# A change to a kernel

A Trainium2 kernel in raw Bass. Each change is traced through the code before it is run; then its result is given, and at the end why.

## The inputs

From the reference program:

~~~python
kernel_name = 'mk_flamingo_gated_d2_seqx_r8_9fe5d6'
~~~

The reference program's inputs, by name, type and shape:

~~~text
x: float32 [16, 64, 256]
ctx_512: float32 [16, 64, 64]
g_xattn: float32 [2]
g_ffn: float32 [2]
L0_xattn_Wq: float32 [2048, 256]
L0_xattn_w_kc_q: float32 [16, 128, 192]
L0_xattn_w_kc_kv: float32 [16, 128, 64]
L0_xattn_W_qr: float32 [16, 192, 64]
L0_xattn_W_kr: float32 [16, 64, 64]
L0_xattn_Wo: float32 [256, 2048]
L0_ffn_router_gate: float32 [8, 256]
L0_ffn_expert_gate_up: float32 [8, 256, 256]
L0_ffn_expert_down: float32 [8, 128, 256]
L1_xattn_Wq: float32 [2048, 256]
L1_xattn_w_kc_q: float32 [16, 128, 192]
L1_xattn_w_kc_kv: float32 [16, 128, 64]
L1_xattn_W_qr: float32 [16, 192, 64]
L1_xattn_W_kr: float32 [16, 64, 64]
L1_xattn_Wo: float32 [256, 2048]
L1_ffn_Wr: float32 [16, 256]
L1_ffn_bias: float32 [16]
L1_ffn_Wg: float32 [16, 256, 128]
L1_ffn_Wu: float32 [16, 256, 128]
L1_ffn_Wd: float32 [16, 128, 256]
L1_ffn_sWg: float32 [256, 128]
L1_ffn_sWu: float32 [256, 128]
L1_ffn_sWd: float32 [128, 256]
~~~

## The kernel

This version passes the check below. Parts that the changes do not touch are left out, as marked.

~~~python
from contextlib import ExitStack
import numpy as np
import concourse.bass as bass
from concourse import mybir
P = 128
NB, S, DM = 16, 64, 256
L, DC = 64, 64
H, K, DQ, R = 16, 128, 192, 64
HP = H // 2
TOK = NB * S
NT = TOK // P
NCH = DM // P
HALF = 512
E0, E1 = 8, 16
INTER = 128
EPS_LN, EPS_TOPK = 1e-5, 1e-9
RSQRT_GUESS = 0x5F3759DF
NEWTON_OPS = 12
BIG = 4.0
F32 = mybir.dt.float32
F32R = mybir.dt.float32r
I32 = mybir.dt.int32
ALU = mybir.AluOpType
ACT = mybir.ActivationFunctionType
AX = mybir.AxisListType.X
QH = DQ // 2
GU = 4 * INTER
PACKF = GU + DM
# ... lines 29 to 32 left out
def build(nc, x, kvT, kvTrot, kv, cosT, sinT, cosR, sinR, cosQ, sinQ, attn0, attn1, ffn0, ffn1,
          router0, router1, bias1, gates, ident_d, iota_d, out):
    with ExitStack() as ctx:
        def sb(name, shape, dt=F32):
            return ctx.enter_context(nc.sbuf_tensor(name, shape, dt))
        def split(name, shape):
            return [sb(f"{name}_{part}", shape, F32R) for part in ("hi", "lo")]
        def sem(name):
            return ctx.enter_context(nc.semaphore(name))
        X = sb("X", [P, NT, DM])
        xn = sb("xn", [P, NT, DM])
        xnT = sb("xnT", [P, NCH, TOK])
        xs = split("xs", [P, NCH, TOK])
        ident = sb("ident", [P, P])
        kbd = sb("kbd", [P, NB, 2 * L])
        vbd = sb("vbd", [P, NB, 2 * DC])
        W = [sb(f"W{u}", [P, max(PACK0, PACK1)]) for u in range(2)]
        WF = [sb(f"WF{u}", [P, PACKF]) for u in range(2)]
        stats = sb("stats", [P, NT, 6])
        meanvar = sb("meanvar", [P, NT, 2])
        rstd, varep, newton = sb("rstd", [P, NT]), sb("varep", [P, NT]), sb("newton", [P, NT])
        gate = sb("gate", [P, 4])
        tgate = sb("tgate", [P, 4])
        wr = [sb("wr0", [P, NCH, E0]), sb("wr1", [P, NCH, E1])]
        bias_s = sb("bias_s", [P, E1])
        iota = sb("iota", [P, E1])
        coef = sb("coef", [P, NT, E1 + 1])
        rt = [sb(f"rt{n}", [P, NT, E1]) for n in range(4)]
        rs = [sb(f"rs{n}", [P, NT]) for n in range(5)]
        cosT_s, sinT_s = sb("cosT_s", [P, L]), sb("sinT_s", [P, L])
        cosR_s, sinR_s = sb("cosR_s", [P, DC]), sb("sinR_s", [P, DC])
        cosQ_s, sinQ_s = sb("cosQ_s", [P, 3, S]), sb("sinQ_s", [P, 3, S])
        A = split("A", [P, NCH, 2 * DQ])
        qc = sb("qc", [P, 2, TOK])
        qs = sb("qs", [P, 2, TOK])
        qb = sb("qb", [P, 2, TOK])
        G = sb("G", [P, TOK])
        probs = sb("probs", [P, NT, 2, L])
        rowmax = sb("rowmax", [P, NT, 2])
        rowsum = sb("rowsum", [P, NT, 2])
        rowrec = sb("rowrec", [P, NT, 2])
        PT = sb("PT", [P, HP, TOK])
        N_sb = sb("N_sb", [P, HP, DM])
        Wp = sb("Wp", [P, 3, 2 * DC])
        T1 = sb("T1", [P, 2 * DC])
        M = split("M", [P, NCH, 2 * DC])
        kvT_s, kvTrot_s, kv_s = qc[:, 0, :], qc[:, 1, :], qs[:, 0, :]
        ropeA, ropeB = qb[:, 0, :], qb[:, 1, :]
        WG = [split(f"WG{u}", [P, GU]) for u in range(2)]
        WD = [split(f"WD{u}", [P, DM]) for u in range(2)]
        silu = sb("silu", [P, 2, HALF])
        hid = sb("hid", [P, 2, HALF])
        hT = [split(f"hT{u}", [P, TOK]) for u in range(2)]
        psum = [ctx.enter_context(nc.psum_tensor(f"ps{n}", [P, HALF], F32)) for n in range(8)]
        x_loaded = [sem(f"x_loaded{k}") for k in range(2)]
        const_loaded, kv_loaded, ident_loaded = sem("const_loaded"), sem("kv_loaded"), sem("ident_loaded")
        gate_ready, zeros_ready = sem("gate_ready"), sem("zeros_ready")
        kv_step, kv_ready = sem("kv_step"), sem("kv_ready")
# ... lines 91 to 101 left out
        class AttnSems:
            def __init__(s, n):
# ... lines 104 to 106 left out
                s.wp, s.wp_ev = sem(p + "wp"), sem(p + "wp_ev")
                s.t1, s.t1_ev = sem(p + "t1"), sem(p + "t1_ev")
                s.m, s.m_hi, s.m_ev = sem(p + "m"), sem(p + "m_hi"), sem(p + "m_ev")
                s.n, s.n_ev = sem(p + "n"), sem(p + "n_ev")
                s.q, s.q_ev = sem(p + "q"), sem(p + "q_ev")
                s.g, s.g_ev = sem(p + "g"), sem(p + "g_ev")
                s.s = sem(p + "s")
                s.max, s.sub = sem(p + "max"), sem(p + "sub")
                s.exp, s.sum = sem(p + "exp"), sem(p + "sum")
                s.rec, s.p = sem(p + "rec"), sem(p + "p")
                s.t, s.t_ev = sem(p + "t"), sem(p + "t_ev")
                s.c, s.c_ev = sem(p + "c"), sem(p + "c_ev")
                s.o, s.x = sem(p + "o"), sem(p + "x")
        class FfnSems:
            def __init__(s, n):
# ... lines 122 to 124 left out
                s.dhi, s.wd = sem(p + "dhi"), sem(p + "wd")
                s.logits, s.route, s.rexp = sem(p + "logits"), sem(p + "route"), sem(p + "rexp")
                s.gu = sem(p + "gu")
                s.silu, s.hid = sem(p + "silu"), sem(p + "hid")
                s.hhi, s.h = sem(p + "hhi"), sem(p + "h")
                s.d, s.x = sem(p + "d"), sem(p + "x")
        ln = [LnSems(n) for n in range(4)]
        at = [AttnSems(n) for n in range(2)]
        ff = [FfnSems(n) for n in range(2)]
        EXPERTS = [E0, E1 + 1]
        @block.sync
        def _(sp):
            def row(a, n):
                return a[bass.ds(n, 1)].rearrange("a p c -> (a p) c")
            xv = x.rearrange("(t p) d -> p t d", p=P)
            for k in range(2):
                sp.dma_start(X[:, 4 * k:4 * k + 4, :], xv[:, 4 * k:4 * k + 4, :]).then_inc(x_loaded[k], 16)
            sp.dma_start(ident[:], ident_d).then_inc(ident_loaded, 16)
            sp.dma_start(W[0][:, 0:PACK0], attn0[0]).then_inc(at[0].w[0], 16)
            for dst, src in ((kvT_s, kvT), (kvTrot_s, kvTrot), (kv_s, kv), (cosT_s[:], cosT),
                             (sinT_s[:], sinT), (cosR_s[:], cosR), (sinR_s[:], sinR)):
                sp.dma_start(dst, src).then_inc(kv_loaded, 16)
            for dst, src in ((cosQ_s[:], cosQ), (sinQ_s[:], sinQ), (gate[:], gates), (bias_s[:], bias1),
                             (iota[:], iota_d), (wr[0][:], router0), (wr[1][:], router1)):
                sp.dma_start(dst, src).then_inc(const_loaded, 16)
            sp.dma_start(W[1][:, 0:PACK0], attn0[1]).then_inc(at[0].w[1], 16)
            for u in range(2):
                sp.dma_start(WF[u][:], ffn0[u]).then_inc(ff[0].w[u], 16)
            with sp.Fori(0, HP // 2 - 1) as j:
                for u in range(2):
# ... lines 155 to 170 left out
            with sp.Fori(0, (EXPERTS[1] - 3) // 2) as j:
                for u in range(2):
                    sp.wait_ge(ff[1].wd, 2 * j + u + 1)
                    sp.dma_start(WF[u][:], row(ffn1, 2 * j + 2 + u)).then_inc(ff[1].w[u], 16)
            sp.wait_ge(ff[1].wd, EXPERTS[1] - 2)
            sp.dma_start(WF[0][:], ffn1[EXPERTS[1] - 1]).then_inc(ff[1].w[0], 16)
            ov = out.rearrange("(t p) d -> p t d", p=P)
            for t in range(NT):
                sp.wait_ge(ff[1].x, NT * (EXPERTS[1] - 1) + t + 1)
                sp.dma_start(ov[:, t, :], X[:, t, :]).then_inc(out_written, 16)
            sp.wait_ge(out_written, 16 * NT)
        @block.gpsimd
        def _(pool):
            nc.gpsimd.memset(vbd[:], 0.0).then_inc(zeros_ready, 1)
            nc.gpsimd.memset(kbd[:], 0.0).then_inc(zeros_ready, 1)
            nc.gpsimd.memset(coef[:], 1.0).then_inc(zeros_ready, 1)
            def normalise(s):
                with pool.Fori(0, HP) as i:
                    for h in range(2):
                        pool.wait_ge(s.rec, 2 * i + h + 1)
                        part = probs[:, 4 * h:4 * h + 4]
                        nc.gpsimd.tensor_tensor(
                            part, part, rowrec[:, 4 * h:4 * h + 4, :].unsqueeze(3).to_broadcast([P, 4, 2, L]),
                            ALU.mult).then_inc(s.p, 1)
            def split_weights(n):
                s = ff[n]
                def gate_up(e, u):
                    pool.wait_ge(s.ghi, e + 1)
                    nc.gpsimd.tensor_tensor(WG[u][1][:], WF[u][:, 0:GU], WG[u][0][:].bitcast(F32),
                                            ALU.subtract).then_inc(s.wg, 1)
                def down(e, u):
                    pool.wait_ge(s.dhi, e + 1)
                    nc.gpsimd.tensor_tensor(WD[u][1][:], WF[u][:, GU:PACKF], WD[u][0][:].bitcast(F32),
                                            ALU.subtract).then_inc(s.wd, 1)
# ... lines 205 to 214 left out
                    gate_up(e, e % 2)
                    down(e - 1, (e - 1) % 2)
                down(EXPERTS[n] - 1, (EXPERTS[n] - 1) % 2)
            normalise(at[0])
            split_weights(0)
            normalise(at[1])
            split_weights(1)
        @block.tensor
        def _(pe):
            def product(dst, lhs, rhs, start=True, stop=True):
                nc.tensor.matmul(dst, lhs[0], rhs[0], start=start, stop=False)
                nc.tensor.matmul(dst, lhs[0], rhs[1], start=False, stop=False)
                return nc.tensor.matmul(dst, lhs[1], rhs[0], start=False, stop=stop)
            def cut(parts, *index):
                return [part[index] for part in parts]
            def transpose_tiles(n, g, banks):
                for b in range(2):
                    for k in range(2):
# ... lines 233 to 251 left out
            def scores(s, i):
                for h in range(2):
# ... lines 254 to 260 left out
                    last.then_inc(s.s, 1)
            def transposes(s, i, banks):
                for h in range(2):
                    pe.wait_ge(s.p, 2 * i + h + 1)
                    for t in range(4):
                        last = nc.tensor.transpose(psum[banks[h]][:, t * P:(t + 1) * P],
                                                   probs[:, 4 * h + t].rearrange("p a l -> p (a l)"), ident[:])
                    last.then_inc(s.t, 1)
            def context_and_output(s):
                pe.wait_ge(s.t_ev, 2 * HP)
                for b in range(NB):
                    if b >= 8:
                        pe.wait_ge(s.c_ev, b - 7)
                    nc.tensor.matmul(psum[b % 8][:, :], vbd[:, b, :], PT[:, :, b * S:(b + 1) * S],
                                     start=True, stop=True).then_inc(s.c, 1)
                pe.wait_ge(s.n_ev, HP)
                for t in range(NT):
                    pe.wait_ge(s.c_ev, max(2 * t + 2, t + 9))
                    for p in range(HP):
                        last = nc.tensor.matmul(psum[t][:, 0:DM], PT[:, p, t * P:(t + 1) * P], N_sb[:, p, :],
                                                start=(p == 0), stop=(p == HP - 1))
                    last.then_inc(s.o, 1)
            def attention0():
                s = at[0]
# ... lines 285 to 301 left out
                def body(i, u, count, first=False, final=False):
# ... lines 303 to 333 left out
                                                        start=(k == 0), stop=(k == 2))
                        last.then_inc(s.g, 1)
                    if first:
                        pe.wait_ge(kv_ready, 2)
                    else:
                        pe.wait_ge(s.t_ev, 2 * i)
                    scores(s, i)
                pe.wait_ge(s.w[0], 16)
# ... lines 342 to 344 left out
                    body(2 * j + 1, 1, j + 1)
                    body(2 * j + 2, 0, j + 2)
                body(HP - 1, 1, HP // 2, final=True)
                transposes(s, HP - 1, (6, 7))
                context_and_output(s)
            def attention1():
                s = at[1]
# ... lines 352 to 371 left out
                def body(i, u, count, first=False, final=False):
# ... lines 373 to 396 left out
                    if not final:
                        pe.wait_ge(s.t1_ev, i + 2)
                        m(W[1 - u])
                    if not first:
                        pe.wait_ge(s.t_ev, 2 * i)
                body(0, 0, 1, first=True)
                with pe.Fori(0, HP // 2 - 1) as j:
                    body(2 * j + 1, 1, j + 1)
                    body(2 * j + 2, 0, j + 2)
                body(HP - 1, 1, HP // 2, final=True)
                transposes(s, HP - 1, (0, 1))
                context_and_output(s)
            def first_score_weights():
                s = at[1]
# ... lines 411 to 445 left out
                def down(i, u, first=False):
                    pe.wait_ge(s.wd, i + 1)
                    for t in range(NT):
                        if t % 4 == 0:
                            pe.wait_ge(s.h, 2 * i + t // 4 + 1)
                        if t % 2 == 0 and not first:
                            pe.wait_ge(s.x, NT * (i - 1) + t + 2)
                        last = product(psum[4 + t // 2][:, (t % 2) * DM:(t % 2 + 1) * DM],
                                       cut(hT[u], slice(None), slice(t * P, (t + 1) * P)), cut(WD[u], slice(None)))
                        if t % 2:
                            last.then_inc(s.d, 1)
# ... lines 457 to 493 left out
        def _(act):
            def copy(dst, src):
                return nc.scalar.activation(dst, src, ACT.Copy)
            def transposed_tiles(n, g, banks):
                for b in range(2):
# ... lines 499 to 501 left out
                    if n % 2:
                        copy(xnT[:, :, tk], src)
                    copy(xs[0][:, :, tk], src).then_inc(ln[n].hi, 1)
            def exps(s, i, h):
                act.wait_ge(s.sub, 2 * i + h + 1)
                part = probs[:, 4 * h:4 * h + 4]
                nc.scalar.activation(part, part, ACT.Exp).then_inc(s.exp, 1)
            def queries(s, i):
                for h in range(2):
                    act.wait_ge(s.g, 2 * i + h + 1)
                    copy(G[:, h * HALF:(h + 1) * HALF], psum[4 + h][:]).then_inc(s.g_ev, 1)
            def transposed(s, i, banks):
                for h in range(2):
                    act.wait_ge(s.t, 2 * i + h + 1)
                    copy(PT[:, bass.ds(i, 1), h * HALF:(h + 1) * HALF].rearrange("p a t -> p (a t)"),
                         psum[banks[h]][:]).then_inc(s.t_ev, 1)
            def out_weights(s, i, bank):
                act.wait_ge(s.n, i + 1)
                copy(N_sb[:, bass.ds(i, 1), :].rearrange("p a t -> p (a t)"), psum[bank][:, 0:DM]).then_inc(s.n_ev, 1)
            def score_weights(s, i, bank, rows, sets):
                act.wait_ge(s.wp, i + 1)
                copy(Wp[0:rows, 0:sets, :],
                     psum[bank][0:rows, 0:sets * P].rearrange("p (c d) -> p c d", c=sets)).then_inc(s.wp_ev, 1)
            def context(s):
                for b in range(NB):
                    act.wait_ge(s.c, b + 1)
                    copy(PT[:, :, b * S:(b + 1) * S],
                         psum[b % 8][:].rearrange("p (h s) -> p h s", h=HP)).then_inc(s.c_ev, 1)
            def gate_up_upper(n, e, u, count):
                act.wait_ge(ff[n].w[u], 16 * count)
                copy(WG[u][0][:], WF[u][:, 0:GU]).then_inc(ff[n].ghi, 1)
            def down_upper(n, u):
                copy(WD[u][0][:], WF[u][:, GU:PACKF]).then_inc(ff[n].dhi, 1)
            def first_experts(n):
                for e in range(2):
                    gate_up_upper(n, e, e, 1)
                    down_upper(n, e)
            def attention0():
                s = at[0]
                def query_weights(i):
                    for c in range(NCH):
                        act.wait_ge(s.a, 2 * i + c + 1)
                        copy(A[0][:, c, :], psum[c][:, 0:2 * DQ]).then_inc(s.a_hi, 1)
                def body(i, first=False, final=False):
                    if not first:
                        exps(s, i - 1, 0)
                        exps(s, i - 1, 1)
                        transposed(s, i - 1, (6, 7))
                    if not final:
                        query_weights(i + 1)
                    score_weights(s, i, 3, P, 3)
                    out_weights(s, i, 2)
                    queries(s, i)
                query_weights(0)
                transposed_tiles(0, 1, (6, 7))
                body(0, first=True)
                with act.Fori(1, HP - 1) as i:
                    body(i)
                first_experts(0)
                body(HP - 1, final=True)
                exps(s, HP - 1, 0)
                exps(s, HP - 1, 1)
                transposed(s, HP - 1, (6, 7))
                context(s)
            def t1_and_m(i, which):
                s = at[1]
                if which == 0:
                    act.wait_ge(s.t1, i + 1)
                    copy(T1[:], psum[3][:, 0:2 * DC]).then_inc(s.t1_ev, 1)
                else:
                    act.wait_ge(s.m, i + 1)
                    copy(M[0][:], psum[3][:, 0:4 * DC].rearrange("p (c r) -> p c r", c=NCH)).then_inc(s.m_hi, 1)
            def attention1():
                s = at[1]
                def body(i, first=False, final=False):
                    if not final:
                        score_weights(s, i + 1, 2, QH, 2)
                    if not first:
                        exps(s, i - 1, 0)
                        exps(s, i - 1, 1)
                    else:
                        transposed_tiles(2, 1, (6, 7))
                    queries(s, i)
                    if not final:
                        t1_and_m(i + 1, 0)
                    out_weights(s, i, 2)
                    if not first:
                        transposed(s, i - 1, (0, 1))
                    if not final:
                        t1_and_m(i + 1, 1)
                body(0, first=True)
                with act.Fori(1, HP - 1) as i:
                    body(i)
                first_experts(1)
                body(HP - 1, final=True)
                exps(s, HP - 1, 0)
                exps(s, HP - 1, 1)
                transposed(s, HP - 1, (0, 1))
                context(s)
            def experts(n):
                s = ff[n]
                nr = (E0, E1)[n]
                def gates(i, h, first=False):
                    act.wait_ge(s.gu, 4 * i + 2 * h + 1)
                    if not first:
                        act.wait_ge(s.hid, 2 * i + h - 1)
                    nc.scalar.activation(silu[:, h, :], psum[2 * h][:], ACT.Silu).then_inc(s.silu, 1)
                def hidden_upper(i, u, h):
                    act.wait_ge(s.hid, 2 * i + h + 1)
                    copy(hT[u][0][:, h * HALF:(h + 1) * HALF], hid[:, h, :]).then_inc(s.hhi, 1)
                def body(i, u, count, first=False, gu=True, d=True):
                    gates(i, 0, first)
                    if first:
                        transposed_tiles(2 * n + 1, 1, (6, 7))
                    gates(i, 1, first)
                    if gu:
                        act.wait_ge(s.gu, 4 * i + 4)
                        gate_up_upper(n, i + 2, u, count)
                    hidden_upper(i, u, 0)
                    hidden_upper(i, u, 1)
                    if d and not first:
                        act.wait_ge(s.d, NT // 2 * i)
                        down_upper(n, 1 - u)
# ... lines 625 to 648 left out
        def _(dve):
            V = nc.vector
            def normalise(n, g, arrived, lower=None):
# ... lines 652 to 675 left out
                for t in tiles:
                    V.tensor_scalar(xn[:, t, :], X[:, t, :], meanvar[:, t, 0:1], rstd[:, t:t + 1],
                                    ALU.subtract, ALU.mult).then_inc(s.xn, 1)
            def lower_part(n, g, banks):
                for b in range(2):
                    dve.wait_ge(ln[n].hi, 2 * g + b + 1)
                    tk = slice((4 * g + 2 * b) * P, (4 * g + 2 * b + 2) * P)
                    V.tensor_tensor(xs[1][:, :, tk], psum[banks[b]][:].rearrange("p (c k) -> p c k", c=NCH),
                                    xs[0][:, :, tk].bitcast(F32), ALU.subtract).then_inc(ln[n].lo, 1)
            def layer_norm(n, arrived, banks):
                normalise(n, 0, arrived)
                normalise(n, 1, arrived, lower=lambda: lower_part(n, 0, banks))
            def rope_context():
                dve.wait_ge(kv_loaded, 16 * 7)
                nb, hd = NB, DC // 2
                def by_b(a):
                    return a.rearrange("p (b l) -> p b l", b=nb)
                def wide(tbl):
                    return tbl.unsqueeze(1).to_broadcast([P, nb, tbl.shape[1]])
                V.tensor_tensor(by_b(ropeA), by_b(kvT_s), wide(cosT_s[:]), ALU.mult).then_inc(kv_step, 1)
                V.tensor_tensor(by_b(ropeB), by_b(kvTrot_s), wide(sinT_s[:]), ALU.mult).then_inc(kv_step, 1)
                dve.wait_ge(kv_step, 2)
                dve.wait_ge(zeros_ready, 2)
                V.tensor_tensor(kbd[0:DC, :, 0:L], by_b(ropeA)[0:DC], by_b(ropeB)[0:DC], ALU.add).then_inc(kv_step, 1)
                V.tensor_tensor(kbd[DC:P, :, L:2 * L], by_b(ropeA)[DC:P], by_b(ropeB)[DC:P], ALU.add)\
                    .then_inc(kv_ready, 1)
                dve.wait_ge(kv_step, 3)
                dve.wait_ge(kv_ready, 1)
                V.tensor_tensor(by_b(ropeA), by_b(kv_s), wide(cosR_s[:]), ALU.mult).then_inc(kv_step, 1)
                for lo, hi in ((0, hd), (hd, 0)):
                    V.tensor_tensor(by_b(ropeB)[:, :, lo:lo + hd], by_b(kv_s)[:, :, hi:hi + hd],
                                    wide(sinR_s[:, lo:lo + hd]), ALU.mult).then_inc(kv_step, 1)
                dve.wait_ge(kv_step, 6)
                V.tensor_tensor(vbd[0:L, :, 0:DC], by_b(ropeA)[0:L], by_b(ropeB)[0:L], ALU.add).then_inc(kv_step, 1)
                V.tensor_tensor(vbd[L:P, :, DC:2 * DC], by_b(ropeA)[L:P], by_b(ropeB)[L:P], ALU.add)\
                    .then_inc(kv_ready, 1)
                dve.wait_ge(kv_step, 7)
                dve.wait_ge(kv_ready, 2)
            def softmax_shift(s, i):
                for h in range(2):
                    dve.wait_ge(s.s, 2 * i + h + 1)
                    sc = psum[6 + h][:].rearrange("p (t a l) -> p t a l", t=4, a=2)
                    mx = rowmax[:, 4 * h:4 * h + 4, :]
                    V.tensor_reduce(mx, sc, AX, ALU.max).then_inc(s.max, 1)
                    dve.wait_ge(s.max, 2 * i + h + 1)
                    V.tensor_tensor(probs[:, 4 * h:4 * h + 4], sc, mx.unsqueeze(3).to_broadcast([P, 4, 2, L]),
                                    ALU.subtract).then_inc(s.sub, 1)
            def softmax_sums(s, i):
                for h in range(2):
                    dve.wait_ge(s.exp, 2 * i + h + 1)
                    V.tensor_reduce(rowsum[:, 4 * h:4 * h + 4, :], probs[:, 4 * h:4 * h + 4], AX, ALU.add)\
                        .then_inc(s.sum, 1)
                for h in range(2):
                    dve.wait_ge(s.sum, 2 * i + h + 1)
                    V.reciprocal(rowrec[:, 4 * h:4 * h + 4, :], rowsum[:, 4 * h:4 * h + 4, :]).then_inc(s.rec, 1)
            def add_output(s, g, t):
                dve.wait_ge(s.o, t + 1)
                V.scalar_tensor_tensor(X[:, t, :], psum[t][:, 0:DM], tgate[:, g:g + 1], X[:, t, :],
                                       ALU.mult, ALU.add).then_inc(s.x, 1)
                dve.wait_ge(s.x, t + 1)
            def attention0():
                s = at[0]
                def query_weights_lower(i):
                    for c in range(NCH):
                        dve.wait_ge(s.a_hi, 2 * i + c + 1)
                        V.tensor_tensor(A[1][:, c, :], psum[c][:, 0:2 * DQ], A[0][:, c, :].bitcast(F32),
                                        ALU.subtract).then_inc(s.a_ev, 1)
                def rope(i, n):
                    h, j = divmod(n, 3)
                    dve.wait_ge(s.q, 6 * i + n + 1)
                    tk = slice(h * HALF, (h + 1) * HALF)
                    def times(dst, half, tbl):
                        return V.tensor_tensor(dst.rearrange("p (b s) -> p b s", s=S),
                                               psum[n][half, :].rearrange("p (b s) -> p b s", s=S),
                                               tbl[half, j, :].unsqueeze(1).to_broadcast([dst.shape[0], HALF // S, S]),
                                               ALU.mult)
                    if j < 2:
                        times(qc[:, j, tk], slice(0, P), cosQ_s)
                        last = times(qs[:, j, tk], slice(0, P), sinQ_s)
                    else:
                        for a in range(2):
                            src = slice(a * S, (a + 1) * S)
                            times(qb[0:S, a, tk], src, cosQ_s)
                            last = times(qb[S:P, a, tk], src, sinQ_s)
                    last.then_inc(s.q_ev, 1)
                def body(i, first=False, final=False):
                    if not first:
                        softmax_shift(s, i - 1)
                    for n in range(3):
                        rope(i, n)
                    if not first:
                        softmax_sums(s, i - 1)
                    else:
                        normalise(0, 1, lambda t: dve.wait_ge(x_loaded[1], 16))
                        lower_part(0, 1, (6, 7))
                    for n in range(3, 6):
                        rope(i, n)
                    if not final:
                        query_weights_lower(i + 1)
                query_weights_lower(0)
                body(0, first=True)
                with dve.Fori(1, HP - 1) as i:
                    body(i)
                body(HP - 1, final=True)
                softmax_shift(s, HP - 1)
                softmax_sums(s, HP - 1)
            def m_lower(i):
                s = at[1]
                dve.wait_ge(s.m_hi, i + 1)
                V.tensor_tensor(M[1][:], psum[3][:, 0:4 * DC].rearrange("p (c r) -> p c r", c=NCH),
                                M[0][:].bitcast(F32), ALU.subtract).then_inc(s.m_ev, 1)
            def attention1():
                s = at[1]
                m_lower(1)
                with dve.Fori(0, HP - 2) as i:
                    softmax_shift(s, i)
                    softmax_sums(s, i)
                    m_lower(i + 2)
                for i in (HP - 2, HP - 1):
                    softmax_shift(s, i)
                    softmax_sums(s, i)
            def routing(n):
                s, nr, g = ff[n], (E0, E1)[n], 2 + n
                a, b, c, d = (r[:, :, 0:nr] for r in rt)
# ... lines 800 to 804 left out
                def link(op):
                    count[0] += 1
                    op.then_inc(step, 1)
                    dve.wait_ge(step, count[0])
                dve.wait_ge(s.logits, 1)
# ... lines 810 to 840 left out
            def expert_add(n, i, t, chain=False):
                s = ff[n]
                dve.wait_ge(s.d, NT // 2 * i + t // 2 + 1)
                if not isinstance(i, int) or i > 0:
                    dve.wait_ge(s.x, NT * (i - 1) + t + 1)
                V.scalar_tensor_tensor(X[:, t, :], psum[4 + t // 2][:, (t % 2) * DM:(t % 2 + 1) * DM],
                                       coef[:, t, bass.ds(i, 1)], X[:, t, :], ALU.mult, ALU.add).then_inc(s.x, 1)
                if chain:
                    dve.wait_ge(s.x, NT * i + t + 1)
            def experts(n):
                s, ne = ff[n], EXPERTS[n]
                def hidden(i, u):
                    for h in range(2):
                        dve.wait_ge(s.gu, 4 * i + 2 * h + 2)
                        dve.wait_ge(s.silu, 2 * i + h + 1)
                        V.tensor_tensor(hid[:, h, :], silu[:, h, :], psum[2 * h + 1][:], ALU.mult).then_inc(s.hid, 1)
                    for h in range(2):
                        dve.wait_ge(s.hhi, 2 * i + h + 1)
                        V.tensor_tensor(hT[u][1][:, h * HALF:(h + 1) * HALF], hid[:, h, :],
                                        hT[u][0][:, h * HALF:(h + 1) * HALF].bitcast(F32),
                                        ALU.subtract).then_inc(s.h, 1)
                def add(i):
                    for t in range(NT):
                        expert_add(n, i, t)
                lower_part(2 * n + 1, 1, (6, 7))
                hidden(0, 0)
                routing(n)
                hidden(1, 1)
                add(0)
                with dve.Fori(0, (ne - 2) // 2) as j:
                    for k in range(2):
                        hidden(2 * j + 2 + k, k)
                        add(2 * j + 1 + k)
                if ne % 2:
                    hidden(ne - 1, 0)
                    add(ne - 2)
            normalise(0, 0, lambda t: dve.wait_ge(x_loaded[0], 16))
            lower_part(0, 0, (6, 7))
            rope_context()
            dve.wait_ge(const_loaded, 16 * 7)
            attention0()
            dve.wait_ge(gate_ready, 1)
            dve.wait_ge(zeros_ready, 3)
            layer_norm(1, lambda t: add_output(at[0], 0, t), (0, 1))
            experts(0)
            normalise(2, 0, lambda t: expert_add(0, EXPERTS[0] - 1, t, chain=True))
# ... lines 887 to 904 left out
    hd = DC // 2
# ... lines 906 to 917 left out
    half = DQ // 2
# ... lines 919 to 937 left out
        rt = lambda w: np.transpose(w, (0, 1, 3, 2)).reshape(HP, P, -1)
# ... lines 939 to 962 left out
def kernel(**inputs):
# ... lines 964 to 967 left out
    aps = {k: nc.dram_tensor(k, v.shape, F32, kind="ExternalInput").ap() for k, v in arrays.items()}
    out = nc.dram_tensor("out", (TOK, DM), F32, kind="ExternalOutput").ap()
# ... lines 970 to 973 left out
~~~

## The check

Each version is built for the chip and then run in the instruction-level simulator with its race detector on. The run must end, and the outputs must be finite and agree with the reference within bounds. A version can fail by a data race, a semaphore race, a deadlock, NaN or inf, wrong values, a read of memory that it has not written, or a refusal by the build. The simulator fills memory that was never written with NaN and refuses most reads of bytes that still belong to an earlier tile.

## Change 1, to the kernel above

~~~diff
--- before.py
+++ after.py
@@ -40,24 +40,22 @@
         def sem(name):
             return ctx.enter_context(nc.semaphore(name))
         X = sb("X", [P, NT, DM])
-        xn = sb("xn", [P, NT, DM])
-        xnT = sb("xnT", [P, NCH, TOK])
         xs = split("xs", [P, NCH, TOK])
         ident = sb("ident", [P, P])
         kbd = sb("kbd", [P, NB, 2 * L])
-        vbd = sb("vbd", [P, NB, 2 * DC])
+        vbd = split("vbd", [P, NB, 2 * DC])
         W = [sb(f"W{u}", [P, max(PACK0, PACK1)]) for u in range(2)]
         WF = [sb(f"WF{u}", [P, PACKF]) for u in range(2)]
         stats = sb("stats", [P, NT, 6])
         meanvar = sb("meanvar", [P, NT, 2])
         rstd, varep, newton = sb("rstd", [P, NT]), sb("varep", [P, NT]), sb("newton", [P, NT])
         gate = sb("gate", [P, 4])
+        rope_done = sb("rope_done", [P, 1])
         tgate = sb("tgate", [P, 4])
         wr = [sb("wr0", [P, NCH, E0]), sb("wr1", [P, NCH, E1])]
         bias_s = sb("bias_s", [P, E1])
         iota = sb("iota", [P, E1])
         coef = sb("coef", [P, NT, E1 + 1])
-        rt = [sb(f"rt{n}", [P, NT, E1]) for n in range(4)]
         rs = [sb(f"rs{n}", [P, NT]) for n in range(5)]
         cosT_s, sinT_s = sb("cosT_s", [P, L]), sb("sinT_s", [P, L])
         cosR_s, sinR_s = sb("cosR_s", [P, DC]), sb("sinR_s", [P, DC])
@@ -71,20 +69,23 @@
         rowmax = sb("rowmax", [P, NT, 2])
         rowsum = sb("rowsum", [P, NT, 2])
         rowrec = sb("rowrec", [P, NT, 2])
-        PT = sb("PT", [P, HP, TOK])
-        N_sb = sb("N_sb", [P, HP, DM])
+        PT = split("PT", [P, HP, TOK])
+        N = split("N", [P, HP, DM])
         Wp = sb("Wp", [P, 3, 2 * DC])
         T1 = sb("T1", [P, 2 * DC])
-        M = split("M", [P, NCH, 2 * DC])
+        M = [part[:, :, 0:2 * DC] for part in A]
         kvT_s, kvTrot_s, kv_s = qc[:, 0, :], qc[:, 1, :], qs[:, 0, :]
-        ropeA, ropeB = qb[:, 0, :], qb[:, 1, :]
+        ropeA, ropeB = qs[:, 1, :], G[:]
+        xn = qb[:].rearrange("p a (t d) -> p (a t) d", d=DM)
+        xnT = qs
+        hid = qc[:, 0, :].rearrange("p (h t) -> p h t", h=2)
+        silu = qc[:, 1, :].rearrange("p (h t) -> p h t", h=2)
+        hT = [[part[:, u, :] for part in PT] for u in range(2)]
+        rt = [probs[:, n, :, :].rearrange("p a (t e) -> p (a t) e", e=E1) for n in range(4)]
         WG = [split(f"WG{u}", [P, GU]) for u in range(2)]
         WD = [split(f"WD{u}", [P, DM]) for u in range(2)]
-        silu = sb("silu", [P, 2, HALF])
-        hid = sb("hid", [P, 2, HALF])
-        hT = [split(f"hT{u}", [P, TOK]) for u in range(2)]
         psum = [ctx.enter_context(nc.psum_tensor(f"ps{n}", [P, HALF], F32)) for n in range(8)]
-        x_loaded = [sem(f"x_loaded{k}") for k in range(2)]
+        x_loaded = [sem(f"x_loaded{k}") for k in range(4)]
         const_loaded, kv_loaded, ident_loaded = sem("const_loaded"), sem("kv_loaded"), sem("ident_loaded")
         gate_ready, zeros_ready = sem("gate_ready"), sem("zeros_ready")
         kv_step, kv_ready = sem("kv_step"), sem("kv_ready")
@@ -107,15 +108,15 @@
                 s.wp, s.wp_ev = sem(p + "wp"), sem(p + "wp_ev")
                 s.t1, s.t1_ev = sem(p + "t1"), sem(p + "t1_ev")
                 s.m, s.m_hi, s.m_ev = sem(p + "m"), sem(p + "m_hi"), sem(p + "m_ev")
-                s.n, s.n_ev = sem(p + "n"), sem(p + "n_ev")
+                s.n, s.n_hi, s.n_ev = sem(p + "n"), sem(p + "n_hi"), sem(p + "n_ev")
                 s.q, s.q_ev = sem(p + "q"), sem(p + "q_ev")
                 s.g, s.g_ev = sem(p + "g"), sem(p + "g_ev")
                 s.s = sem(p + "s")
                 s.max, s.sub = sem(p + "max"), sem(p + "sub")
                 s.exp, s.sum = sem(p + "exp"), sem(p + "sum")
                 s.rec, s.p = sem(p + "rec"), sem(p + "p")
-                s.t, s.t_ev = sem(p + "t"), sem(p + "t_ev")
-                s.c, s.c_ev = sem(p + "c"), sem(p + "c_ev")
+                s.t, s.t_hi, s.t_ev = sem(p + "t"), sem(p + "t_hi"), sem(p + "t_ev")
+                s.c, s.c_hi, s.c_ev = sem(p + "c"), sem(p + "c_hi"), sem(p + "c_ev")
                 s.o, s.x = sem(p + "o"), sem(p + "x")
         class FfnSems:
             def __init__(s, n):
@@ -125,7 +126,7 @@
                 s.dhi, s.wd = sem(p + "dhi"), sem(p + "wd")
                 s.logits, s.route, s.rexp = sem(p + "logits"), sem(p + "route"), sem(p + "rexp")
                 s.gu = sem(p + "gu")
-                s.silu, s.hid = sem(p + "silu"), sem(p + "hid")
+                s.tanh, s.silu, s.hid = sem(p + "tanh"), sem(p + "silu"), sem(p + "hid")
                 s.hhi, s.h = sem(p + "hhi"), sem(p + "h")
                 s.d, s.x = sem(p + "d"), sem(p + "x")
         ln = [LnSems(n) for n in range(4)]
@@ -137,9 +138,10 @@
             def row(a, n):
                 return a[bass.ds(n, 1)].rearrange("a p c -> (a p) c")
             xv = x.rearrange("(t p) d -> p t d", p=P)
-            for k in range(2):
-                sp.dma_start(X[:, 4 * k:4 * k + 4, :], xv[:, 4 * k:4 * k + 4, :]).then_inc(x_loaded[k], 16)
-            sp.dma_start(ident[:], ident_d).then_inc(ident_loaded, 16)
+            for k in range(4):
+                sp.dma_start(X[:, 2 * k:2 * k + 2, :], xv[:, 2 * k:2 * k + 2, :]).then_inc(x_loaded[k], 16)
+                if k == 1:
+                    sp.dma_start(ident[:], ident_d).then_inc(ident_loaded, 16)
             sp.dma_start(W[0][:, 0:PACK0], attn0[0]).then_inc(at[0].w[0], 16)
             for dst, src in ((kvT_s, kvT), (kvTrot_s, kvTrot), (kv_s, kv), (cosT_s[:], cosT),
                              (sinT_s[:], sinT), (cosR_s[:], cosR), (sinR_s[:], sinR)):
@@ -181,9 +183,38 @@
             sp.wait_ge(out_written, 16 * NT)
         @block.gpsimd
         def _(pool):
-            nc.gpsimd.memset(vbd[:], 0.0).then_inc(zeros_ready, 1)
-            nc.gpsimd.memset(kbd[:], 0.0).then_inc(zeros_ready, 1)
-            nc.gpsimd.memset(coef[:], 1.0).then_inc(zeros_ready, 1)
+            G = nc.gpsimd
+            G.memset(kbd[:], 0.0).then_inc(zeros_ready, 1)
+            for part in vbd:
+                G.memset(part[:].bitcast(F32), 0.0).then_inc(zeros_ready, 1)
+            G.memset(coef[:], 1.0).then_inc(zeros_ready, 1)
+            def rope_context():
+                hd = DC // 2
+                count = [0]
+                def step(*ops):
+                    for op in ops:
+                        op.then_inc(kv_step, 1)
+                    count[0] += len(ops)
+                    pool.wait_ge(kv_step, count[0])
+                def by_b(a):
+                    return a.rearrange("p (b l) -> p b l", b=NB)
+                def wide(tbl):
+                    return tbl.unsqueeze(1).to_broadcast([P, NB, tbl.shape[1]])
+                pool.wait_ge(kv_loaded, 16 * 7)
+                pool.wait_ge(zeros_ready, 3)
+                step(G.tensor_tensor(by_b(ropeA), by_b(kvT_s), wide(cosT_s[:]), ALU.mult),
+                     G.tensor_tensor(by_b(ropeB), by_b(kvTrot_s), wide(sinT_s[:]), ALU.mult))
+                step(G.tensor_tensor(kbd[0:DC, :, 0:L], by_b(ropeA)[0:DC], by_b(ropeB)[0:DC], ALU.add),
+                     G.tensor_tensor(kbd[DC:P, :, L:2 * L], by_b(ropeA)[DC:P], by_b(ropeB)[DC:P], ALU.add))
+                step(G.tensor_tensor(by_b(ropeA), by_b(kv_s), wide(cosR_s[:]), ALU.mult),
+                     *[G.tensor_tensor(by_b(ropeB)[:, :, lo:lo + hd], by_b(kv_s)[:, :, hi:hi + hd],
+                                       wide(sinR_s[:, lo:lo + hd]), ALU.mult) for lo, hi in ((0, hd), (hd, 0))])
+                step(G.tensor_tensor(ropeA, ropeA, ropeB, ALU.add))
+                for half, cols in ((slice(0, L), slice(0, DC)), (slice(L, P), slice(DC, 2 * DC))):
+                    step(G.tensor_copy(vbd[0][half, :, cols], by_b(ropeA)[half]))
+                    step(G.tensor_tensor(vbd[1][half, :, cols], by_b(ropeA)[half],
+                                         vbd[0][half, :, cols].bitcast(F32), ALU.subtract))
+                G.memset(rope_done[:], 0.0).then_inc(kv_ready, 1)
             def normalise(s):
                 with pool.Fori(0, HP) as i:
                     for h in range(2):
@@ -215,6 +246,7 @@
                     gate_up(e, e % 2)
                     down(e - 1, (e - 1) % 2)
                 down(EXPERTS[n] - 1, (EXPERTS[n] - 1) % 2)
+            rope_context()
             normalise(at[0])
             split_weights(0)
             normalise(at[1])
@@ -266,19 +298,27 @@
                         last = nc.tensor.transpose(psum[banks[h]][:, t * P:(t + 1) * P],
                                                    probs[:, 4 * h + t].rearrange("p a l -> p (a l)"), ident[:])
                     last.then_inc(s.t, 1)
+            def context(b, pairs):
+                cols = slice(pairs.start * S, pairs.stop * S)
+                return product(psum[b % 8][:, cols], cut(vbd, slice(None), b),
+                               cut(PT, slice(None), pairs, slice(b * S, (b + 1) * S)))
             def context_and_output(s):
+                early = 6
+                pe.wait_ge(s.t_ev, 2 * HP - 2)
+                pe.wait_ge(s.n_ev, HP)
+                for b in range(early):
+                    context(b, slice(0, HP - 1))
+                transposes(s, HP - 1, (6, 7))
                 pe.wait_ge(s.t_ev, 2 * HP)
                 for b in range(NB):
                     if b >= 8:
                         pe.wait_ge(s.c_ev, b - 7)
-                    nc.tensor.matmul(psum[b % 8][:, :], vbd[:, b, :], PT[:, :, b * S:(b + 1) * S],
-                                     start=True, stop=True).then_inc(s.c, 1)
-                pe.wait_ge(s.n_ev, HP)
+                    context(b, slice(HP - 1, HP) if b < early else slice(0, HP)).then_inc(s.c, 1)
                 for t in range(NT):
                     pe.wait_ge(s.c_ev, max(2 * t + 2, t + 9))
                     for p in range(HP):
-                        last = nc.tensor.matmul(psum[t][:, 0:DM], PT[:, p, t * P:(t + 1) * P], N_sb[:, p, :],
-                                                start=(p == 0), stop=(p == HP - 1))
+                        last = product(psum[t][:, 0:DM], cut(PT, slice(None), p, slice(t * P, (t + 1) * P)),
+                                       cut(N, slice(None), p), start=(p == 0), stop=(p == HP - 1))
                     last.then_inc(s.o, 1)
             def attention0():
                 s = at[0]
@@ -334,7 +374,7 @@
                                                         start=(k == 0), stop=(k == 2))
                         last.then_inc(s.g, 1)
                     if first:
-                        pe.wait_ge(kv_ready, 2)
+                        pe.wait_ge(kv_ready, 1)
                     else:
                         pe.wait_ge(s.t_ev, 2 * i)
                     scores(s, i)
@@ -345,7 +385,6 @@
                     body(2 * j + 1, 1, j + 1)
                     body(2 * j + 2, 0, j + 2)
                 body(HP - 1, 1, HP // 2, final=True)
-                transposes(s, HP - 1, (6, 7))
                 context_and_output(s)
             def attention1():
                 s = at[1]
@@ -397,14 +436,11 @@
                     if not final:
                         pe.wait_ge(s.t1_ev, i + 2)
                         m(W[1 - u])
-                    if not first:
-                        pe.wait_ge(s.t_ev, 2 * i)
                 body(0, 0, 1, first=True)
                 with pe.Fori(0, HP // 2 - 1) as j:
                     body(2 * j + 1, 1, j + 1)
                     body(2 * j + 2, 0, j + 2)
                 body(HP - 1, 1, HP // 2, final=True)
-                transposes(s, HP - 1, (0, 1))
                 context_and_output(s)
             def first_score_weights():
                 s = at[1]
@@ -513,11 +549,11 @@
             def transposed(s, i, banks):
                 for h in range(2):
                     act.wait_ge(s.t, 2 * i + h + 1)
-                    copy(PT[:, bass.ds(i, 1), h * HALF:(h + 1) * HALF].rearrange("p a t -> p (a t)"),
-                         psum[banks[h]][:]).then_inc(s.t_ev, 1)
+                    copy(PT[0][:, bass.ds(i, 1), h * HALF:(h + 1) * HALF].rearrange("p a t -> p (a t)"),
+                         psum[banks[h]][:]).then_inc(s.t_hi, 1)
             def out_weights(s, i, bank):
                 act.wait_ge(s.n, i + 1)
-                copy(N_sb[:, bass.ds(i, 1), :].rearrange("p a t -> p (a t)"), psum[bank][:, 0:DM]).then_inc(s.n_ev, 1)
+                copy(N[0][:, bass.ds(i, 1), :].rearrange("p a t -> p (a t)"), psum[bank][:, 0:DM]).then_inc(s.n_hi, 1)
             def score_weights(s, i, bank, rows, sets):
                 act.wait_ge(s.wp, i + 1)
                 copy(Wp[0:rows, 0:sets, :],
@@ -525,8 +561,8 @@
             def context(s):
                 for b in range(NB):
                     act.wait_ge(s.c, b + 1)
-                    copy(PT[:, :, b * S:(b + 1) * S],
-                         psum[b % 8][:].rearrange("p (h s) -> p h s", h=HP)).then_inc(s.c_ev, 1)
+                    copy(PT[0][:, :, b * S:(b + 1) * S],
+                         psum[b % 8][:].rearrange("p (h s) -> p h s", h=HP)).then_inc(s.c_hi, 1)
             def gate_up_upper(n, e, u, count):
                 act.wait_ge(ff[n].w[u], 16 * count)
                 copy(WG[u][0][:], WF[u][:, 0:GU]).then_inc(ff[n].ghi, 1)
@@ -570,7 +606,7 @@
                     copy(T1[:], psum[3][:, 0:2 * DC]).then_inc(s.t1_ev, 1)
                 else:
                     act.wait_ge(s.m, i + 1)
-                    copy(M[0][:], psum[3][:, 0:4 * DC].rearrange("p (c r) -> p c r", c=NCH)).then_inc(s.m_hi, 1)
+                    copy(M[0], psum[3][:, 0:4 * DC].rearrange("p (c r) -> p c r", c=NCH)).then_inc(s.m_hi, 1)
             def attention1():
                 s = at[1]
                 def body(i, first=False, final=False):
@@ -596,7 +632,7 @@
                 body(HP - 1, final=True)
                 exps(s, HP - 1, 0)
                 exps(s, HP - 1, 1)
-                transposed(s, HP - 1, (0, 1))
+                transposed(s, HP - 1, (6, 7))
                 context(s)
             def experts(n):
                 s = ff[n]
@@ -605,7 +641,7 @@
                     act.wait_ge(s.gu, 4 * i + 2 * h + 1)
                     if not first:
                         act.wait_ge(s.hid, 2 * i + h - 1)
-                    nc.scalar.activation(silu[:, h, :], psum[2 * h][:], ACT.Silu).then_inc(s.silu, 1)
+                    nc.scalar.activation(silu[:, h, :], psum[2 * h][:], ACT.Tanh, scale=0.5).then_inc(s.tanh, 1)
                 def hidden_upper(i, u, h):
                     act.wait_ge(s.hid, 2 * i + h + 1)
                     copy(hT[u][0][:, h * HALF:(h + 1) * HALF], hid[:, h, :]).then_inc(s.hhi, 1)
@@ -685,32 +721,22 @@
             def layer_norm(n, arrived, banks):
                 normalise(n, 0, arrived)
                 normalise(n, 1, arrived, lower=lambda: lower_part(n, 0, banks))
-            def rope_context():
-                dve.wait_ge(kv_loaded, 16 * 7)
-                nb, hd = NB, DC // 2
-                def by_b(a):
-                    return a.rearrange("p (b l) -> p b l", b=nb)
-                def wide(tbl):
-                    return tbl.unsqueeze(1).to_broadcast([P, nb, tbl.shape[1]])
-                V.tensor_tensor(by_b(ropeA), by_b(kvT_s), wide(cosT_s[:]), ALU.mult).then_inc(kv_step, 1)
-                V.tensor_tensor(by_b(ropeB), by_b(kvTrot_s), wide(sinT_s[:]), ALU.mult).then_inc(kv_step, 1)
-                dve.wait_ge(kv_step, 2)
-                dve.wait_ge(zeros_ready, 2)
-                V.tensor_tensor(kbd[0:DC, :, 0:L], by_b(ropeA)[0:DC], by_b(ropeB)[0:DC], ALU.add).then_inc(kv_step, 1)
-                V.tensor_tensor(kbd[DC:P, :, L:2 * L], by_b(ropeA)[DC:P], by_b(ropeB)[DC:P], ALU.add)\
-                    .then_inc(kv_ready, 1)
-                dve.wait_ge(kv_step, 3)
-                dve.wait_ge(kv_ready, 1)
-                V.tensor_tensor(by_b(ropeA), by_b(kv_s), wide(cosR_s[:]), ALU.mult).then_inc(kv_step, 1)
-                for lo, hi in ((0, hd), (hd, 0)):
-                    V.tensor_tensor(by_b(ropeB)[:, :, lo:lo + hd], by_b(kv_s)[:, :, hi:hi + hd],
-                                    wide(sinR_s[:, lo:lo + hd]), ALU.mult).then_inc(kv_step, 1)
-                dve.wait_ge(kv_step, 6)
-                V.tensor_tensor(vbd[0:L, :, 0:DC], by_b(ropeA)[0:L], by_b(ropeB)[0:L], ALU.add).then_inc(kv_step, 1)
-                V.tensor_tensor(vbd[L:P, :, DC:2 * DC], by_b(ropeA)[L:P], by_b(ropeB)[L:P], ALU.add)\
-                    .then_inc(kv_ready, 1)
-                dve.wait_ge(kv_step, 7)
-                dve.wait_ge(kv_ready, 2)
+            def lower(dst, src, upper, done):
+                V.tensor_tensor(dst, src, upper.bitcast(F32), ALU.subtract).then_inc(done, 1)
+            def transposed_lower(s, i, banks):
+                for h in range(2):
+                    dve.wait_ge(s.t_hi, 2 * i + h + 1)
+                    hi, lo = (part[:, bass.ds(i, 1), h * HALF:(h + 1) * HALF].rearrange("p a t -> p (a t)") for part in PT)
+                    lower(lo, psum[banks[h]][:], hi, s.t_ev)
+            def out_weights_lower(s, i, bank):
+                dve.wait_ge(s.n_hi, i + 1)
+                hi, lo = (part[:, bass.ds(i, 1), :].rearrange("p a t -> p (a t)") for part in N)
+                lower(lo, psum[bank][:, 0:DM], hi, s.n_ev)
+            def context_lower(s):
+                for b in range(NB):
+                    dve.wait_ge(s.c_hi, b + 1)
+                    hi, lo = (part[:, :, b * S:(b + 1) * S] for part in PT)
+                    lower(lo, psum[b % 8][:].rearrange("p (h s) -> p h s", h=HP), hi, s.c_ev)
             def softmax_shift(s, i):
                 for h in range(2):
                     dve.wait_ge(s.s, 2 * i + h + 1)
@@ -761,39 +787,48 @@
                 def body(i, first=False, final=False):
                     if not first:
                         softmax_shift(s, i - 1)
-                    for n in range(3):
+                    rope(i, 0)
+                    if not first:
+                        softmax_sums(s, i - 1)
+                    rope(i, 1)
+                    rope(i, 2)
+                    for n in range(3, 6):
                         rope(i, n)
                     if not first:
-                        softmax_sums(s, i - 1)
-                    else:
-                        normalise(0, 1, lambda t: dve.wait_ge(x_loaded[1], 16))
-                        lower_part(0, 1, (6, 7))
-                    for n in range(3, 6):
-                        rope(i, n)
+                        transposed_lower(s, i - 1, (6, 7))
                     if not final:
                         query_weights_lower(i + 1)
+                    out_weights_lower(s, i, 2)
                 query_weights_lower(0)
+                lower_part(0, 1, (6, 7))
+                dve.wait_ge(const_loaded, 16 * 7)
+                dve.wait_ge(kv_ready, 1)
                 body(0, first=True)
                 with dve.Fori(1, HP - 1) as i:
                     body(i)
                 body(HP - 1, final=True)
                 softmax_shift(s, HP - 1)
                 softmax_sums(s, HP - 1)
+                transposed_lower(s, HP - 1, (6, 7))
+                context_lower(s)
             def m_lower(i):
                 s = at[1]
                 dve.wait_ge(s.m_hi, i + 1)
-                V.tensor_tensor(M[1][:], psum[3][:, 0:4 * DC].rearrange("p (c r) -> p c r", c=NCH),
-                                M[0][:].bitcast(F32), ALU.subtract).then_inc(s.m_ev, 1)
+                V.tensor_tensor(M[1], psum[3][:, 0:4 * DC].rearrange("p (c r) -> p c r", c=NCH),
+                                M[0].bitcast(F32), ALU.subtract).then_inc(s.m_ev, 1)
             def attention1():
                 s = at[1]
-                m_lower(1)
-                with dve.Fori(0, HP - 2) as i:
+                out_weights_lower(s, 0, 2)
+                with dve.Fori(0, HP - 1) as i:
                     softmax_shift(s, i)
+                    m_lower(i + 1)
                     softmax_sums(s, i)
-                    m_lower(i + 2)
-                for i in (HP - 2, HP - 1):
-                    softmax_shift(s, i)
-                    softmax_sums(s, i)
+                    out_weights_lower(s, i + 1, 2)
+                    transposed_lower(s, i, (0, 1))
+                softmax_shift(s, HP - 1)
+                softmax_sums(s, HP - 1)
+                transposed_lower(s, HP - 1, (6, 7))
+                context_lower(s)
             def routing(n):
                 s, nr, g = ff[n], (E0, E1)[n], 2 + n
                 a, b, c, d = (r[:, :, 0:nr] for r in rt)
@@ -852,8 +887,12 @@
                 def hidden(i, u):
                     for h in range(2):
                         dve.wait_ge(s.gu, 4 * i + 2 * h + 2)
+                        dve.wait_ge(s.tanh, 2 * i + h + 1)
+                        V.scalar_tensor_tensor(silu[:, h, :], silu[:, h, :], 1.0, psum[2 * h][:], ALU.add,
+                                               ALU.mult).then_inc(s.silu, 1)
                         dve.wait_ge(s.silu, 2 * i + h + 1)
-                        V.tensor_tensor(hid[:, h, :], silu[:, h, :], psum[2 * h + 1][:], ALU.mult).then_inc(s.hid, 1)
+                        V.scalar_tensor_tensor(hid[:, h, :], silu[:, h, :], 0.5, psum[2 * h + 1][:], ALU.mult,
+                                               ALU.mult).then_inc(s.hid, 1)
                     for h in range(2):
                         dve.wait_ge(s.hhi, 2 * i + h + 1)
                         V.tensor_tensor(hT[u][1][:, h * HALF:(h + 1) * HALF], hid[:, h, :],
@@ -874,13 +913,10 @@
                 if ne % 2:
                     hidden(ne - 1, 0)
                     add(ne - 2)
-            normalise(0, 0, lambda t: dve.wait_ge(x_loaded[0], 16))
-            lower_part(0, 0, (6, 7))
-            rope_context()
-            dve.wait_ge(const_loaded, 16 * 7)
+            layer_norm(0, lambda t: dve.wait_ge(x_loaded[t // 2], 16), (6, 7))
             attention0()
             dve.wait_ge(gate_ready, 1)
-            dve.wait_ge(zeros_ready, 3)
+            dve.wait_ge(zeros_ready, 4)
             layer_norm(1, lambda t: add_output(at[0], 0, t), (0, 1))
             experts(0)
             normalise(2, 0, lambda t: expert_add(0, EXPERTS[0] - 1, t, chain=True))
~~~

### Trace

**Step 1. The hunks in order.**
- Buffers: `xn`, `xnT`, `rt`, `silu`, `hid`, `hT` and `M` stop being tensors. `xn` becomes `qb`, `xnT` becomes `qs`, `hid`/`silu` become `qc`, `hT` becomes pairs 0 and 1 of `PT`, `rt` becomes `probs`, and `M` becomes columns 0:128 of `A`. `vbd`, `PT` and `N` become hi/lo pairs. `ropeA, ropeB` become `qs[:, 1, :], G[:]`.
- Semaphores: adds `n_hi`, `t_hi`, `c_hi`, `tanh`; `x_loaded` grows to 4.
- sync: X arrives in four DMAs.
- gpsimd: four zero memsets, then `rope_context` with `kv_step`, then one `kv_ready`.
- tensor: split context and output products, six early contexts, last transposes in banks 6 and 7, `kv_ready` wait of 1, and the `t_ev` wait removed from attention1's body.
- scalar: upper copies signal `*_hi`; Tanh replaces Silu.
- vector: new lower parts, reordered attention bodies, two-step silu, `zeros_ready` 4.

**Step 2. Space.** Added: `vbd` 8192, `PT` 32768, `N` 8192, `rope_done` 4, in total 49156 bytes per partition. Removed: `xn` 8192, `xnT` 8192, `rt` 2048, `M` 2048, `silu` 4096, `hid` 4096, `hT` 16384, in total 45056. Growth is 4100 bytes. `PACK0` and `PACK1` are left out, so the total cannot be formed.

**Step 3. Views.** `qb` is 2x1024, so `(t d)` with d=256 gives 2*4 = 8 tiles. A `probs[:, n]` slice is 2x64, and e=16 gives 8 tiles of 16. `qc[:, 0, :]` gives 2x512. The shapes match what was removed. The local `G = nc.gpsimd` hides the tensor only in the pool function, and `ropeB` was taken outside it.

**Step 4. Does pool rope work race with itself or with the new aliases?** `step` waits after increments 2, 4, 7, 8, 9, 10, 11, 12. The Trainium skill's GPSIMD page warns that consecutive Pool instructions do not hold the eight cores together without a wait on the producer; each dependent pair here has that wait. `zeros_ready` reaches 3 once `kbd` and both `vbd` memsets are done, ahead of `coef` in the same queue. Operands are all SBUF. The `rope_done` memset signals only after `kv_step` 12. DVE executes `dve.wait_ge(kv_ready, 1)` before the first rope writes `qc` and `qs`, and ACT writes `G` only after PE used those results. Ordered. The tensor engine also waits for 1, which covers both `vbd` parts.

**Step 5. Can rope overwrite `xn` in `qb` before PE transposes it?** `rope(0, 2)` writes `qb`. Before it, `lower_part(0, 1, (6, 7))` waits for `ln[0].hi` 3 and 4, which ACT raises after the transposes of group 1. `layer_norm` covers group 0. `x_loaded[t // 2]` maps tiles 0..7 to 0..3. Closed. PE's order around group 1 is left out of the print; no printed line makes it need a rope first.

**Step 6. Attention0 waits, trip i=1.** DVE: shift(0), rope(1,0), sums(0), ropes 1 to 5, `transposed_lower(0)` waiting `t_hi` 1 and 2, query lower(2), `out_weights_lower(1)` waiting `n_hi` 2. ACT: exps(0), transposed(0), query weights(2), score weights(1), out weights(1), queries(1). PE's printed `wait_ge(s.t_ev, 2 * i)` before scores(1) needs 2, given before DVE asks for scores(1). No cycle. At i=7, `n_ev` reaches 8 before shift(7).

**Step 7. Attention1: is the removed `t_ev` wait still needed for banks 0 and 1?** Transposes(i) overwrite these after `s.p` 2i+1. That follows `rec` for i, issued on DVE after `transposed_lower(i-1)`. VectorE is strict FIFO by the Trainium skill's TensorE page, and `rec` comes later with waits on `s.sum` between. For i=1: the reads of transposes(0) end trip 0, while `rec` 3 is in trip 1. For i=6 the same holds. ACT's read precedes through `t_hi`. Other uses of those banks in the omitted body cannot be judged.

**Step 8. Can the new DVE order in attention1 hang?** Trips i=0..6 do `m_lower(1..7)`, the same set as before. Trip 0: `n_hi` 1, scores 0, `m_hi` 2 (end of ACT body 0), exps(0) in ACT body 1, `n_hi` 2 in ACT body 1, then `t_hi` 2. PE's G for pair 1 needs `m_ev` 2, given before sums(0). Trip 6 ends with `n_ev` 8 and `t_ev` 14, just what PE asks. The final body prints no scores outside it, so scores(i) sit in body i, and shift(i) before `m_lower(i+1)` makes no cycle.

**Step 9. Early contexts.** b=0..5 write columns 0:448 of banks 0..5; later the second product with start writes 448:512. Does the second start damage the first part? The Trainium skill's PSUM page says that such a matmul clears written-bits, not data. The first part is complete and never accumulated again. Bank 2 is free by `n_ev` 8, and in attention1 banks 0 and 1 by `t_ev` 14. Banks 3, 4 and 5 feed M, Wp and G operands; the waits of their consumers are partly left out. Banks 6 and 7 are transposed into after `s.p`, hence after the shifts read them, and reused after `t_ev` 16.

**Step 10. Context and output.** ACT overwrites `PT[0]` columns of b after `c`, DVE overwrites `PT[1]` after `c_hi`. For b=8, `c_ev` 1 frees bank 0. Output t=0 waits 9, t=7 waits 16. Three matmuls per pair, with start only on the first of p=0.

**Step 11. Silu and other aliases.** (tanh(x/2)+1)*x, then *0.5*up, equals silu(x)*up. Each instruction has one PSUM input. `silu` now rises after DVE has read bank 2h. ACT reuses the buffer after `hid` 2i+h-1. `hT` in `PT` is first written after DVE has seen all `s.o`; attention1 rewrites `PT` after the last down product, in PE order. `M` in `A` is written after attention0's queries. `rt` in `probs` is used between the attentions. `xnT` is written only for odd n, when `qs` is idle.

**Step 12. Element type.** `vbd` is zeroed through `bitcast(F32)` but multiplied as F32R. Zeros are exact in either. Whether a builder check objects, the Trainium skill does not say, so no failure follows.

**Step 13. Weighing.** No printed line gives a race, a cycle or a wrong value. The riskiest new access is transposes(i) rewriting banks 0 and 1 without `t_ev`; the line that closes it is `pe.wait_ge(s.p, 2 * i + h + 1)`, fed by DVE after `transposed_lower(s, i, (0, 1))` of the preceding trip. What remains is the omitted body and the unformed space total. The forecast is a pass.

Verdict before the run: it passes the check (chance of passing: 76 in 100).

### Result

The version passed the check.

## Why change 1 passed

A near version failed with a data race:

~~~text
PsumBankConflict: PSUM bank conflict (core 0): PE WRITE(ps2) and the earlier DVE READ(ps2) both use PSUM bank 2, partitions 0-31, and nothing orders them: the earlier instruction is DVE instruction #274 and engine PE is only synchronized with DVE instructions through #273.
Prior Instruction I-3285 : DVE TensorTensor wait:S[at0_n_hi]>=8 out=[dt.float32r@N_lo_set+1792:[[2048, 128], [1, 256]]] in=[dt.float32@ps2_set:[[512, 128], [1, 256]], dt.float32@N_hi_set+1792:[[2048, 128], [1, 256]]] op=AluOpType.subtract  update:S[at0_n_ev]++1
[cut]
~~~

From that version to this one:

~~~diff
--- before.py
+++ after.py
@@ -306,4 +306,5 @@
                 early = 6
                 pe.wait_ge(s.t_ev, 2 * HP - 2)
+                pe.wait_ge(s.n_ev, HP)
                 for b in range(early):
                     context(b, slice(0, HP - 1))
@@ -314,5 +315,4 @@
                         pe.wait_ge(s.c_ev, b - 7)
                     context(b, slice(HP - 1, HP) if b < early else slice(0, HP)).then_inc(s.c, 1)
-                pe.wait_ge(s.n_ev, HP)
                 for t in range(NT):
                     pe.wait_ge(s.c_ev, max(2 * t + 2, t + 9))
~~~

The most fragile place is `context_and_output`. PE now writes banks 0 to 5 for six early contexts, and without the right wait DVE may still be reading bank 2 for a lower part.

In attention0's last body, DVE issues `transposed_lower(s, i - 1, (6, 7))` and then `out_weights_lower(s, i, 2)`. The second reads bank 2 for pair 7. `pe.wait_ge(s.t_ev, 2 * HP - 2)` needs 14, reached by the first, so it says nothing about the second. `pe.wait_ge(s.n_ev, HP)` needs 8, reached only when that bank 2 read is complete. It stands before `for b in range(early):`.

The near version kept this wait after the contexts. Its message names a PE write of `ps2` against DVE instruction #274, which waits for `at0_n_hi` 8 and writes `N_lo` at 1792 = 7 * 256, so it is pair 7. PE was synchronized only through #273, likely the second half of `transposed_lower` for pair 6. The PE write is likely `context(2, ...)`, since `psum[b % 8]` is bank 2 for b = 2.

The rule comes from the message and the Trainium skill's PSUM page: two engines may not use one bank and quadrant unordered. The later second start into the same bank is sound because it clears written-bits, not data.

On a chip. No chip run of this version is shown, and a pass in the simulator leaves that open.

The trace in hindsight. The forecast was right. Step 9 decided it: bank 2 is "free by `n_ev` 8", the edge that the near version lacked.

Step 11 is false in "`rt` in `probs` is used between the attentions": `experts(n)` calls `routing(n)` for both layers, so the second use follows attention1.

Step 1 counts "four zero memsets": `kbd` and the two `vbd` parts are set to 0.0, but `coef` is set to 1.0.

Step 8 puts "`n_hi` 1" in trip 0; `out_weights_lower(s, 0, 2)` stands before the loop.

Step 9 says "Banks 3, 4 and 5 feed M, Wp and G operands"; in attention0 `rope` also reads `psum[n]` for n = 0 to 5. Those DVE reads precede `out_weights_lower` for pair 7, so `n_ev` 8 covers them.

Steps 5, 7, 8 and 9 rested partly on left-out PE lines. The pass settles for the checker the space total, the `bitcast(F32)` memset and the removed `t_ev` wait.

To carry over. When PE work is moved earlier into PSUM banks whose evacuation has been split between ACT and DVE, list the last DVE read of each bank and check that a wait before the first write covers that very read. A semaphore raised by the preceding DVE instruction does not cover it.
